# A change to a kernel

A Trainium2 kernel in raw Bass. Each change is traced through the code before it is run; then its result is given, and at the end why.

## The inputs

From the reference program:

~~~python
kernel_name = 'mk_recurrent_d2_jaxref_r8_ea5fa5'
~~~

The reference program's inputs, by name, type and shape:

~~~text
L0_attn_x: float32 [2, 512, 512]
L0_ffn_gate_w: float32 [512, 8]
L0_ffn_up_w: float32 [512, 1024]
L0_ffn_down_w: float32 [1024, 512]
L0_ffn_fc1_w: float32 [512, 256]
L0_ffn_fc2_w: float32 [256, 512]
L0_ffn_expert_w: float32 [256, 256]
L0_ffn_ln_gamma: float32 [512]
L0_ffn_ln_beta: float32 [512]
L1_attn_norm_w: float32 [512]
L1_attn_in_proj_w: float32 [18560, 512]
L1_attn_conv_w: float32 [10240, 4]
L1_attn_conv_b: float32 [10240]
L1_attn_dt_bias: float32 [128]
L1_attn_A_log: float32 [128]
L1_attn_Dp: float32 [128]
L1_attn_gnorm_w: float32 [8192]
L1_attn_out_proj_w: float32 [512, 8192]
L1_ffn_gate_q: int32 [1792, 512]
L1_ffn_gate_s: float32 [1792, 4]
L1_ffn_up_q: int32 [1792, 512]
L1_ffn_up_s: float32 [1792, 4]
L1_ffn_down_q: int32 [512, 1792]
L1_ffn_down_s: float32 [512, 14]
~~~

## The kernel

This version passes the check below. Parts that the changes do not touch are left out, as marked.

~~~python
from contextlib import ExitStack
import concourse.bass as bass
from concourse import mybir
F32 = mybir.dt.float32
U32 = mybir.dt.uint32
I32 = mybir.dt.int32
F32R = mybir.dt.float32r
ALU = mybir.AluOpType
ACT = mybir.ActivationFunctionType
P = 128
T = 1024
NT = T // P
D = 512
# ... lines 14 to 16 left out
TB = SEQ // P
TOPK = 6
# ... lines 19 to 44 left out
def chain_on(eng, sem):
    n = [0]
    def link(ins):
        n[0] += 1
        ins.then_inc(sem, 1)
        eng.wait_ge(sem, n[0])
    return link
# ... lines 52 to 55 left out
def layer0(nc, a, x1, x1_mv, ident, x1_dram, x1_stored, table):
    with ExitStack() as ctx:
# ... lines 58 to 78 left out
        shifted = sb("shifted", [P, 2, TOPK, D])
        mixed = sb("mixed", [P, TB, D])
        routed = latT
        z = power
        raw = shifted[:].rearrange("p i j d -> p (i j d)")
        dft = raw[:, 0:KD * D].rearrange("p (k n) -> p k n", k=KD)
        upw = raw[:, KD * D:].rearrange("p (k n) -> p k n", k=KD)
        fc1w = mixed[:, 0:KD * LAT // D, :].rearrange("p a d -> p (a d)").rearrange("p (k n) -> p k n", k=KD)
# ... lines 87 to 94 left out
        top = sb("top", [P, NT, 8])
        delay = sb("delay", [P, NT, 8], U32)
        at = sb("at", [P, NT, 8], U32)
        negmax = sb("negmax", [P, NT])
        wexp = sb("wexp", [P, NT, 8])
        wsum = sb("wsum", [P, NT])
        wrec = sb("wrec", [P, NT])
# ... lines 102 to 108 left out
        dft_split = sem("dft_split")
        up_hi_ready = sem("up_hi_ready")
# ... lines 111 to 116 left out
        dve_chain = sem("dve_chain")
# ... lines 118 to 126 left out
        topk_ready = sem("topk_ready")
        weights_ready = sem("weights_ready")
        gathered = [sem(f"gathered{i}") for i in range(2)]
        mixed_ready = sem("mixed_ready")
# ... lines 131 to 173 left out
        def _(pe):
# ... lines 175 to 186 left out
            pe.wait_ge(dft_split, 2)
            pe.wait_ge(xn_lo_ready, NT)
            for n in range(NB):
# ... lines 190 to 207 left out
                    mm.then_inc(pe_a, 1)
                pe.wait_ge(idft_down_loaded, 32)
                for t in range(TB):
                    i = d_corr(n, t)
                    turn(dve_took, i)
                    for k in range(KD):
                        mm = nc.tensor.matmul(ps_d[:, i % 4, :], power[:, k, t * P:(t + 1) * P],
                                              idft[:, k, :], start=(k == 0), stop=(k == KD - 1))
                    mm.then_inc(pe_d, 1)
                pe.wait_ge(dft_split, 4)
                for m in range(KL):
                    i = a_lat(n, m)
                    turn(act_took, i)
                    for k in range(KD):
                        at = slice(m * P, (m + 1) * P)
                        mm = three_passes(nc, ps_a[:, i % 4, :], fc1w_hi[:, k, at], fc1w_lo[:, k, at],
                                          xnT_hi[:, k, cols], xnT_lo[:, k, cols], k == 0, k == KD - 1)
                    mm.then_inc(pe_a, 1)
                for t in range(TB):
                    i = d_log(n, t)
                    turn(dve_took, i)
                    for k in range(KD):
                        at = slice(n * SEQ + t * P, n * SEQ + (t + 1) * P)
                        mm = three_passes(nc, ps_d[:, i % 4, 0:NE], xnT_hi[:, k, at], xnT_lo[:, k, at],
                                          gatew_hi[:, k, :], gatew_lo[:, k, :], k == 0, k == KD - 1)
                    mm.then_inc(pe_d, 1)
                pe.wait_ge(act_took, a_lat(n, KL - 1) + 1)
                for m in range(KL):
                    i = a_exo(n, m)
                    for k in range(KL):
                        mm = nc.tensor.matmul(ps_a[:, i % 4, :], expw[:, k, m * P:(m + 1) * P],
                                              latT[:, k, :], start=(k == 0), stop=(k == KL - 1))
                    mm.then_inc(pe_a, 1)
                pe.wait_ge(squared, (n + 1) * KU)
                for t in range(TB):
                    i = d_shared(n, t)
                    turn(dve_took, i)
                    for k in range(KU):
                        mm = nc.tensor.matmul(ps_d[:, i % 4, :], hid[:, k, t * P:(t + 1) * P],
                                              downw[:, k, :], start=(k == 0), stop=(k == KU - 1))
                    mm.then_inc(pe_d, 1)
                    j = a_rout(n, t)
                    pe.wait_ge(act_took, max(a_exo(n, KL - 1) + 1, j - 3))
                    for k in range(KL):
                        mm = nc.tensor.matmul(ps_a[:, j % 4, :], exoT[:, k, t * P:(t + 1) * P],
                                              fc2w[:, k, :], start=(k == 0), stop=(k == KL - 1))
                    mm.then_inc(pe_a, 1)
        def up_hi(act, k):
            nc.scalar.activation(upw_hi[:, k, :], upw[:, k, :], ACT.Copy).then_inc(up_hi_ready, 1)
        @block.scalar
        def _(act):
            act.wait_ge(var_ready, NT)
            nc.scalar.activation(std[:], mv[:, :, 1], ACT.Sqrt).then_inc(std_ready, 1)
            act.wait_ge(dft_loaded, 16)
            nc.scalar.activation(dft_hi[:], dft, ACT.Copy).then_inc(dft_split, 1)
            for t in range(NT):
                act.wait_ge(pe_a, t + 1)
                nc.scalar.activation(xnT_hi[:, :, t * P:(t + 1) * P],
                                     ps_a[:, t % 4, :].rearrange("p (k c) -> p k c", k=KD),
                                     ACT.Copy).then_inc(act_took, 1)
            act.wait_ge(up_loaded, 16)
            for k in range(2):
                up_hi(act, k)
            for n in range(NB):
                for m in range(KD):
                    i = a_dft(n, m)
                    act.wait_ge(pe_a, i + 1)
                    if n:
                        act.wait_ge(x1_ready, (n - 1) * TB + m + 1)
                    nc.scalar.activation(power[:, m, :], ps_a[:, i % 4, :], ACT.Square).then_inc(act_took, 1)
                    if n == 0 and m + 2 < KD:
                        up_hi(act, m + 2)
                if n == 0:
                    act.wait_ge(small_loaded, 64)
                    nc.scalar.activation(fc1w_hi[:], fc1w, ACT.Copy).then_inc(up_hi_ready, 1)
                    nc.scalar.activation(gatew_hi[:], gatew[:], ACT.Copy).then_inc(up_hi_ready, 1)
                    act.wait_ge(table_stored, 32 * NT)
                for m in range(KU):
                    i = a_up(n, m)
                    act.wait_ge(pe_a, i + 1)
# ... lines 288 to 293 stand in the diff
                    nc.scalar.activation(latT[:, m, :], ps_a[:, i % 4, :], ACT.Copy).then_inc(act_took, 1)
                for m in range(KL):
# ... lines 296 to 306 stand in the diff
                        i = a_rout(n, t)
                        act.wait_ge(pe_a, i + 1)
                        act.wait_ge(dve_took, d_log(n, TB - 1) + 1)
                        if t >= 2:
                            act.wait_ge(z_ready, g - 1)
                        nc.scalar.activation(routed[:, t % 2, :], ps_a[:, i % 4, :], ACT.Copy,
                                             scale=rsum[:, g:g + 1]).then_inc(act_took, 1)
                    if t >= 2:
                        act.wait_ge(affine_ready, g - 1)
                        nc.scalar.activation(z[:, t - 2, :], z[:, t - 2, :], ACT.Silu).then_inc(silu_ready, 1)
                    if 1 <= t <= TB:
                        act.wait_ge(zvar_ready, g)
                        nc.scalar.activation(zstd[:, g - 1:g], zmv[:, g - 1, 1:2], ACT.Sqrt).then_inc(zstd_ready, 1)
        @block.vector
        def _(dve):
            link = chain_on(dve, dve_chain)
            def xn_rest(t):
                c = slice(t * P, (t + 1) * P)
                dve.wait_ge(act_took, t + 1)
                nc.vector.tensor_tensor(xnT_lo[:, :, c], ps_a[:, t % 4, :].rearrange("p (k c) -> p k c", k=KD),
                                        xnT_hi[:, :, c].bitcast(F32), ALU.subtract).then_inc(xn_lo_ready, 1)
            for t in range(NT):
                dve.wait_ge(x_loaded[t], 16)
                link(nc.vector.bn_stats(stats[:, t, :], x1[:, t, :]))
                link(nc.vector.bn_aggr(mv[:, t, :], stats[:, t, :]))
                nc.vector.tensor_scalar(mv[:, t, 1:2], mv[:, t, 1:2], EPS, None, ALU.add).then_inc(var_ready, 1)
            dve.wait_ge(std_ready, 1)
            link(nc.vector.reciprocal(rstd[:], std[:]))
            for t in range(NT):
                nc.vector.tensor_scalar(xn[:, t, :], x1[:, t, :], mv[:, t, 0:1], rstd[:, t:t + 1],
                                        ALU.subtract, ALU.mult).then_inc(xn_ready, 1)
                if t >= 2:
                    xn_rest(t - 2)
            for t in (NT - 2, NT - 1):
                xn_rest(t)
            for k in range(KD):
# ... lines 343 to 348 stand in the diff
                    g, i = n * TB + t, d_corr(n, t)
                    dve.wait_ge(pe_d, i + 1)
                    link(nc.vector.max(top[:, g, :], ps_d[:, i % 4, :]))
                    nc.vector.max_index(delay[:, g, :], top[:, g, :], ps_d[:, i % 4, :]).then_inc(dve_took, 1)
                    dve.wait_ge(dve_took, i + 1)
# ... lines 354 to 379 stand in the diff
                        i = d_shared(n, t)
                        dve.wait_ge(pe_d, i + 1)
                        dve.wait_ge(act_took, a_rout(n, t) + 1)
                        nc.vector.tensor_tensor(z[:, t, :], ps_d[:, i % 4, :], routed[:, t % 2, :],
                                                ALU.add).then_inc(z_ready, 1)
                        dve.wait_ge(z_ready, g + 1)
                        nc.vector.bn_stats(zstats[:, g, :], z[:, t, :]).then_inc(dve_took, 1)
                        dve.wait_ge(dve_took, i + 1)
                        link(nc.vector.bn_aggr(zmv[:, g, :], zstats[:, g, :]))
                        nc.vector.tensor_scalar(zmv[:, g, 1:2], zmv[:, g, 1:2], EPS, None,
                                                ALU.add).then_inc(zvar_ready, 1)
                    if 1 <= t <= TB:
                        u = g - 1
                        dve.wait_ge(zstd_ready, u + 1)
                        link(nc.vector.reciprocal(zrstd[:, u:u + 1], zstd[:, u:u + 1]))
                        link(nc.vector.scalar_tensor_tensor(z[:, t - 1, :], z[:, t - 1, :], zmv[:, u, 0:1], gamma[:],
                                                            ALU.subtract, ALU.mult))
                        nc.vector.scalar_tensor_tensor(z[:, t - 1, :], z[:, t - 1, :], zrstd[:, u:u + 1], beta[:],
                                                       ALU.mult, ALU.add).then_inc(affine_ready, 1)
                    if t >= 2:
                        u = g - 2
                        dve.wait_ge(silu_ready, u + 1)
                        dve.wait_ge(mixed_ready, u + 1)
                        link(nc.vector.tensor_tensor(mixed[:, t - 2, :], mixed[:, t - 2, :], z[:, t - 2, :], ALU.mult))
                        nc.vector.tensor_tensor(x1[:, u, :], x1[:, u, :], mixed[:, t - 2, :],
                                                ALU.add).then_inc(x1_ready, 1)
                        dve.wait_ge(x1_ready, u + 1)
                        link(nc.vector.bn_stats(stats[:, u, :], x1[:, u, :]))
                        link(nc.vector.bn_aggr(x1_mv[:, u, :], stats[:, u, :]))
        @block.gpsimd
        def _(pool):
            pool.wait_ge(dft_split, 1)
            nc.gpsimd.tensor_tensor(dft_lo[:], dft, dft_hi[:].bitcast(F32), ALU.subtract).then_inc(dft_split, 1)
            pool.wait_ge(up_hi_ready, KD + 1)
            nc.gpsimd.tensor_tensor(fc1w_lo[:], fc1w, fc1w_hi[:].bitcast(F32), ALU.subtract).then_inc(dft_split, 1)
            pool.wait_ge(up_hi_ready, KD + 2)
            nc.gpsimd.tensor_tensor(gatew_lo[:], gatew[:], gatew_hi[:].bitcast(F32),
                                    ALU.subtract).then_inc(dft_split, 1)
            for n in range(NB):
                for m in range(KU):
                    pool.wait_ge(act_took, a_up(n, m) + 1)
                    nc.gpsimd.tensor_tensor(hid[:, m, :], hid[:, m, :], hid[:, m, :], ALU.mult).then_inc(squared, 1)
                for t in range(TB):
                    g = n * TB + t
                    pool.wait_ge(table_stored, 32 * NT)
                    pool.wait_ge(topk_ready, g + 1)
                    if g >= 2:
                        pool.wait_ge(mixed_ready, g - 1)
                    for j in range(TOPK):
                        nc.gpsimd.indirect_dma_start(
                            shifted[:, g % 2, j, :], None, table.rearrange("r (c o) -> (r c) o", o=1),
                            bass.IndirectOffsetOnAxis(ap=at[:, g, j:j + 1], axis=0)).then_inc(gathered[g % 2], 16)
class Weights:
    def __init__(self, sem, sb):
        self.raw = sb("w_raw", [P, 2, 2 * KD * P])
        self.hi = sb("w_hi", [P, 2, 2 * KD * P], F32R)
        self.lo = sb("w_lo", [P, 2, 2 * KD * P], F32R)
        self.stage = sb("g_stage", [P, 4, D])
        self.loaded = [sem(f"w_loaded{b}") for b in range(2)]
        self.hi_ready, self.lo_ready = sem("w_hi_ready"), sem("w_lo_ready")
        self.g_stored = [sem(f"g_stored{i}") for i in range(4)]
def layer1_inputs(nc, a, xn, mv, x1_stored, ident, ones, h_hi, h_lo, group_dram, acs_dram, g_dram, weights):
    with ExitStack() as ctx:
        sem = Sems(nc, ctx)
        def sb(name, shape, dt=F32):
            return ctx.enter_context(nc.sbuf_tensor(name, shape, dt))
        var_eps = sb("m_var_eps", [P, NT])
        std = sb("m_std", [P, NT])
        rstd = sb("m_rstd", [P, NT])
        meansq = sb("m_meansq", [P, NT])
        rms = sb("m_rms", [P, NT])
        rrms = sb("m_rrms", [P, NT])
        normw = sb("m_normw", [P, KD])
        wdt = sb("m_wdt", [P, KD, HEADS])
        wdt_hi = sb("m_wdt_hi", [P, KD, HEADS], F32R)
        wdt_lo = sb("m_wdt_lo", [P, KD, HEADS], F32R)
        dtb = sb("m_dtb", [P, 1])
        alog = sb("m_alog", [P, 1])
        aexp = sb("m_aexp", [P, 1])
        dt = sb("m_dt", [P, T])
# ... lines 460 to 488 left out
        dve_chain = sem("m_dve_chain")
# ... lines 490 to 623 left out
        def act_step_terms(act):
            for n in range(NB):
                act.wait_ge(dt_proj, n + 1)
                nc.scalar.activation(v[:, n, :], ps[:, 4 + n, :], ACT.Identity, bias=dtb[:, 0:1]).then_inc(v_ready, 1)
# ... lines 628 to 630 left out
            for n in range(NB):
                act.wait_ge(act_chain, n + 1)
                nc.scalar.activation(e[:, n, :], rest[:, n, :], ACT.Exp, scale=-1.0).then_inc(act_chain, 1)
            nc.scalar.activation(aexp[:], alog[:], ACT.Exp).then_inc(aexp_ready, 1)
            for n in range(NB):
                act.wait_ge(act_chain, NB + n + 1)
                nc.scalar.activation(u1[:, n, :], e[:, n, :], ACT.Identity, bias=ones[:, 0:1]).then_inc(u1_ready, 1)
# ... lines 638 to 641 left out
        def act_decay(act, n):
            for t in range(n * TB, (n + 1) * TB):
                act.wait_ge(acs_ready, t + 1)
                last = acs[:, (t + 1) * P - 1:(t + 1) * P]
                ins = nc.scalar.activation(decay[:, t * P:(t + 1) * P], acs[:, t * P:(t + 1) * P], ACT.Exp,
                                           bias=last, scale=-1.0)
            ins.then_inc(decay_ready, 1)
            for i, t in enumerate((n * TB + 1, n * TB + 2)):
                ins = nc.scalar.activation(lastdecay[:, 2 * n + i:2 * n + i + 1],
                                           acs[:, (t + 1) * P - 1:(t + 1) * P], ACT.Exp)
            ins.then_inc(decay_ready, 1)
        def dve_rest(n):
            nc.vector.wait_ge(u1_ready, n + 1)
            nc.vector.scalar_tensor_tensor(rest[:, n, :], u1[:, n, :], -1.0, e[:, n, :], ALU.add,
                                           ALU.subtract).then_inc(rest_ready, 1)
        def dve_dt(link, n):
# ... lines 658 to 660 left out
            link(dve.scalar_tensor_tensor(rest[:, n, :], v[:, n, :], 0.0, rest[:, n, :], ALU.max, ALU.subtract))
            dve.wait_ge(ln_ready, n + 1)
            dve.tensor_tensor(dt[:, c], rest[:, n, :], u1[:, n, :], ALU.add).then_inc(dt_ready, 1)
            dve.wait_ge(dt_ready, n + 1)
            dve.wait_ge(aexp_ready, 1)
            link(dve.tensor_scalar(step, dt[:, c], aexp[:, 0:1], -1.0, ALU.mult, ALU.mult))
            dve.wait_ge(ones_ready, 1)
            for t in range(TB):
                at = slice((n * TB + t) * P, (n * TB + t + 1) * P)
                dve.tensor_tensor_scan(acs[:, at], ones[:], step[:, t * P:(t + 1) * P], 0.0, ALU.mult,
                                       ALU.add).then_inc(acs_ready, 1)
        def dve_decay(n):
            dve, c = nc.vector, slice(n * SEQ, (n + 1) * SEQ)
            dve.wait_ge(decay_ready, 2 * (n + 1))
            dve.tensor_tensor(decay[:, c], decay[:, c], dt[:, c], ALU.mult).then_inc(dd_ready, 1)
            for i in (2 * n, 2 * n + 1):
                dve.tensor_scalar(diag[:, i, :], ident[:], lastdecay[:, i:i + 1], None,
                                  ALU.mult).then_inc(dd_ready, 1)
# ... lines 679 to 698 left out
        def dve_groups(dve, m, n):
            h = half_at(m, n)
            for k in (2, 3):
                for part in range(2):
# ... lines 703 to 705 left out
                    nc.vector.scalar_tensor_tensor(dst, ps[:, 2 * (k % 2) + part, :], gu_s[:, m, part, k:k + 1], dst,
                                                   ALU.mult, ALU.add).then_inc(group_added, 1)
        def dve_inner(dve, m, n):
# ... lines 709 to 714 left out
            nc.vector.tensor_tensor(gated(m) if n == 0 else inner1[:, m, :], sum_a(n, 0), sum_a(n, 1),
                                    ALU.mult).then_inc(inner_ready[n], 1)
        def dve_scale_down(dve, i):
            dve.wait_ge(d_loaded[i % 3], 32 * (i // 3 + 1))
            nc.vector.tensor_tensor(d_w[:, i % 3, :], d_q[:, i % 2, :], d_w[:, i % 3, :],
                                    ALU.mult).then_inc(d_scaled, 1)
        def dve_turned(dve, t):
# ... lines 722 to 726 left out
            if t:
# ... lines 728 to 733 left out
                nc.vector.tensor_tensor(hw[:, s % 2], ps[:, 6 + s % 2, :].rearrange("p (k c) -> p k c", k=KD),
                                        normw[:].unsqueeze(2).to_broadcast((P, KD, P)), ALU.mult).then_inc(hw_ready, 1)
# ... lines 736 to 892 left out
        def _(dve):
            link = chain_on(dve, dve_chain)
            nc.vector.tensor_scalar(var_eps[:], mv[:, :, 1], EPS, None, ALU.add).then_inc(var_ready, 1)
            dve.wait_ge(std_ready, 1)
            link(nc.vector.reciprocal(rstd[:], std[:]))
            dve.wait_ge(x1_stored, 16 * NT)
            for t in range(2):
                nc.vector.tensor_scalar(xn[:, t, :], xn[:, t, :], mv[:, t, 0:1], rstd[:, t:t + 1],
                                        ALU.subtract, ALU.mult).then_inc(xn_ready, 1)
            link(nc.vector.tensor_tensor(meansq[:], rstd[:], rstd[:], ALU.mult))
            link(nc.vector.tensor_tensor(meansq[:], meansq[:], mv[:, :, 1], ALU.mult))
            nc.vector.tensor_scalar(meansq[:], meansq[:], EPS, None, ALU.add).then_inc(meansq_ready, 1)
            for t in range(2, NT):
                nc.vector.tensor_scalar(xn[:, t, :], xn[:, t, :], mv[:, t, 0:1], rstd[:, t:t + 1],
                                        ALU.subtract, ALU.mult).then_inc(xn_ready, 1)
                if t == 2:
                    dve.wait_ge(rms_ready, 1)
                    nc.vector.reciprocal(rrms[:], rms[:]).then_inc(rrms_ready, 1)
# ... lines 911 to 915 left out
            for m in range(KI):
# ... lines 917 to 925 left out
                if m in (2, 3):
                    dve_dt(link, m - 2)
# ... lines 928 to 939 left out
        def _(pool):
# ... lines 941 to 945 left out
            def add_sums(m, n):
                for part in range(2):
                    pool.wait_ge(group_added, 4 * half_at(m, n) + 2 + part + 1)
                    nc.gpsimd.tensor_tensor(sum_a(n, part), sum_a(n, part), sum_b[:, 2 * n + part, :],
                                            ALU.add).then_inc(sum_ready, 1)
# ... lines 951 to 988 left out
    before, after = ("Y", "X") if k < BC_SLOT else ("X", "Y")
# ... lines 990 to 1003 left out
def mixer(nc, a, acc, ident, ones, h_hi, h_lo, group_dram, acs_dram, x1_dram, g_dram, weights, out):
    with ExitStack() as ctx:
# ... lines 1006 to 1150 left out
        def product(eng, tensor_tensor, t):
            eng.wait_ge(op_took, (UNITS - NB + t // TB) * TB + t % TB + 1)
            eng.wait_ge(back[t // TB], 32)
            tensor_tensor(acc[:, t, :], acc[:, t, :], ffn_b(t), ALU.mult).then_inc(product_ready, 1)
        def dve_total(dve, t):
            dve.wait_ge(product_ready, t + 1)
            dve.wait_ge(back[t // TB], 32)
            nc.vector.tensor_tensor(acc[:, t, :], acc[:, t, :], x1_b[:, t % TB, :], ALU.add).then_inc(out_ready, 1)
# ... lines 1159 to 1328 left out
        def act_diff(act, v, k, first=False):
            if not first:
                act.wait_ge(done["DIAG"], v.u * KC + k - 1)
            for h in (2 * k, 2 * k + 1):
                act.wait_ge(rows_loaded[h % 4], 16 * (v.u * (HG // 4) + h // 4 + 1))
                for i in range(TB):
                    c = slice(i * P, (i + 1) * P)
                    ins = nc.scalar.activation(lm[:, h % 4, c], rows[:, h % 4, c], ACT.Relu,
                                               bias=steps[:, v.b, 2, i, h:h + 1], scale=-1.0)
                ins.then_inc(diff_ready, 1)
        def act_exps(act, v, k):
            for h in (2 * k, 2 * k + 1):
                act.wait_ge(diff_ready, v.at(HG, h))
                nc.scalar.activation(lm[:, h % 4, :], lm[:, h % 4, :], ACT.Exp, scale=-1.0).then_inc(exp_ready, 1)
        def act_scale(act, v, k, first=False):
            if not first:
                act.wait_ge(took["OFF"], v.u * KC + k - 1)
            for h in (2 * k, 2 * k + 1):
                e = h % 2
                nc.scalar.activation(scale[e * HP:(e + 1) * HP, k % 2, :], rows[e * HP:(e + 1) * HP, h % 4, P:],
                                     ACT.Exp).then_inc(scale_ready, 1)
        def act_tap(act, v, i, src):
# ... lines 1351 to 1355 left out
            nc.scalar.activation(cv[:, i % 2, :], src, ACT.Identity,
                                 bias=par[:, v.b, 40 + j:41 + j],
# ... lines 1358 to 1428 left out
        def dve_state(dve, v, k, src, c):
# ... lines 1430 to 1436 left out
            for e in range(2):
                h, cols = 2 * k + e, slice(e * HP, (e + 1) * HP)
                ins = nc.vector.scalar_tensor_tensor(
                    state[:, k % 2, c, cols], state[:, k % 2, c - 1, cols], cdecay[:, v.b, c - 1, h:h + 1],
                    src[:, c * P + e * HP:c * P + (e + 1) * HP], ALU.mult, ALU.add)
            ins.then_inc(state_chain if c == 1 else took["ST"], 1)
        def dve_turn(dve, v, k, src):
# ... lines 1444 to 1446 left out
            nc.vector.tensor_tensor(hdd[:, k % 2].rearrange("p c (h e) -> p c h e", h=2), by_head[:, 0:TB - 1],
                                    steps[:, v.b, 1, 0:TB - 1, pair].unsqueeze(3).to_broadcast((P, TB - 1, 2, HP)),
                                    ALU.mult)
            nc.vector.tensor_tensor(hdt[:, k % 2].rearrange("p c (h e) -> p c h e", h=2), by_head,
                                    steps[:, v.b, 0, :, pair].unsqueeze(3).to_broadcast((P, TB, 2, HP)),
                                    ALU.mult).then_inc(took["T"], 1)
        def dve_conv(dve, v, i, src, d):
# ... lines 1454 to 1459 left out
            nc.vector.scalar_tensor_tensor(dst, src[:, 0:SEQ - d], par[:, v.b, 4 * j + 3 - d:4 * j + 4 - d],
                                           dst, ALU.mult, ALU.add).then_inc(conv_chain if d < 3 else took["H"], 1)
        def dve_silu(dve, v, i, th):
            dve.wait_ge(th_ready, v.at(NCONV, i))
            nc.vector.scalar_tensor_tensor(conv_tile(v, i), th, 1.0, cv[:, i % 2, :], ALU.add,
                                           ALU.mult).then_inc(tile_ready, 1)
        def dve_gate(dve, v, k, src):
            dve.wait_ge(tg_ready, v.at(KC, k))
            nc.vector.scalar_tensor_tensor(gate[:, k, :], tg[:], 1.0, src, ALU.add, ALU.mult).then_inc(took["G"], 1)
        def dve_cb(dve, v, src):
            dve.wait_ge(done["CB"], v.at(1, 0))
            nc.vector.tensor_tensor(cbt[:, v.b], src.rearrange("p (c i) -> p c i", c=TB),
                                    mask[:].unsqueeze(1).to_broadcast((P, TB, P)), ALU.mult).then_inc(took["CB"], 1)
# ... lines 1473 to 1475 left out
        def dve_skip(dve, v):
            dve.wait_ge(par_loaded[v.b], 48 * (v.g + 1))
            nc.vector.tensor_scalar(skip4[:, v.b], par[:, v.b, 50:58], 4.0, None, ALU.mult).then_inc(skip_ready, 1)
        def dve_y_lo(dve, un, k):
            dve.wait_ge(sq_ready, un.at(KC, k))
            nc.vector.scalar_tensor_tensor(y_lo[:, k % 2, :], bank(un, ("DIAG", 0, k)), par[:, un.b, 58 + k:59 + k],
                                           y_hi[:, k % 2, :].bitcast(F32), ALU.mult,
                                           ALU.subtract).then_inc(y_lo_ready, 1)
        def dve_ssq(dve, v, src):
            dve.wait_ge(ssq_done, v.at(1, 0))
            nc.vector.tensor_scalar(meansq[:], src[:, 3 * P:3 * P + TB], 1.0 / CG, 256 * EPS, ALU.mult,
                                    ALU.add).then_inc(ssq_took, 1)
        def dve_rrms(dve, v):
            dve.wait_ge(rms_ready, v.at(1, 0))
            nc.vector.reciprocal(rrms[:], rms[:]).then_inc(rrms_ready, 1)
            dve.wait_ge(rrms_ready, v.at(1, 0))
            dve.wait_ge(op_done, v.at(KC, KC - 1))
        def dve_out_tile(dve, v, t):
            nc.vector.scalar_tensor_tensor(acc[:, v.b * TB + t, :], ps_o[:, t, :], rrms[:, t:t + 1],
                                           acc[:, v.b * TB + t, :], ALU.mult, ALU.add).then_inc(op_took, 1)
# ... lines 1496 to 1499 left out
        def dve_yoff(dve, un, k):
            dve.wait_ge(done["OFF"], un.at(KC, k))
            dve.wait_ge(scale_ready, un.at(HG, 2 * k + 1))
            nc.vector.tensor_tensor(yoff[:], bank(un, ("OFF", 0, k))[:, 0:3 * P], scale[:, k % 2, :],
                                    ALU.mult).then_inc(took["OFF"], 1)
        def dve_y_skip(dve, un, k):
# ... lines 1506 to 1508 left out
            nc.vector.scalar_tensor_tensor(y, hid[:, k, :], skip4[:, un.b, k:k + 1], y, ALU.mult,
                                           ALU.add).then_inc(y_chain, 1)
        def dve_y_carried(dve, un, k):
# ... lines 1512 to 1514 left out
            nc.vector.tensor_tensor(y, y, yoff[:], ALU.add).then_inc(y_chain, 1)
        def dve_y_gated(dve, un, k):
            y = bank(un, ("DIAG", 0, k))
            dve.wait_ge(y_chain, (un.u * KC + k) * 2 + 2)
            nc.vector.tensor_tensor(y, y, gate[:, k, :], ALU.mult).then_inc(y_ready, 1)
# ... lines 1520 to 1593 left out
        def pool_sum(pool, un, k):
# ... lines 1595 to 1599 left out
            nc.gpsimd.tensor_tensor(ssq[:], sq[:, 0, :] if k == 1 else ssq[:], sq[:, k % 2, :],
                                    ALU.add).then_inc(ssq_ready, 1)
        def pool_m(pool, v, k):
            pool.wait_ge(took["CB"], v.at(1, 0))
            for h in (2 * k, 2 * k + 1):
                pool.wait_ge(exp_ready, v.at(HG, h))
                nc.gpsimd.tensor_tensor(lm[:, h % 4, :], lm[:, h % 4, :], cbt[:, v.b].rearrange("p c i -> p (c i)"),
                                        ALU.mult).then_inc(m_ready, 1)
# ... lines 1608 to 1745 left out
~~~

## The check

Each version is built for the chip and then run in the instruction-level simulator with its race detector on. The run must end, and the outputs must be finite and agree with the reference within bounds. A version can fail by a data race, a semaphore race, a deadlock, NaN or inf, wrong values, a read of memory that it has not written, or a refusal by the build. The simulator fills memory that was never written with NaN and refuses most reads of bytes that still belong to an earlier tile.

## Change 1, to the kernel above

~~~diff
--- before.py
+++ after.py
@@ -288,6 +288,11 @@
                     if n:
                         act.wait_ge(pe_d, d_shared(n - 1, TB - 1) + 1)
                     nc.scalar.activation(hid[:, m, :], ps_a[:, i % 4, :], ACT.Relu).then_inc(act_took, 1)
+                for t in range(TB):
+                    g = n * TB + t
+                    act.wait_ge(topk_ready, g + 1)
+                    nc.scalar.activation(wexp[:, g, 0:TOPK], top[:, g, 0:TOPK], ACT.Exp, bias=negmax[:, g:g + 1],
+                                         accum_out=wsum[:, g:g + 1]).then_inc(weights_ready, 1)
                 for m in range(KL):
                     i = a_lat(n, m)
                     act.wait_ge(pe_a, i + 1)
@@ -296,11 +301,6 @@
                     i = a_exo(n, m)
                     act.wait_ge(pe_a, i + 1)
                     nc.scalar.activation(exoT[:, m, :], ps_a[:, i % 4, :], ACT.Copy).then_inc(act_took, 1)
-                for t in range(TB):
-                    g = n * TB + t
-                    act.wait_ge(topk_ready, g + 1)
-                    nc.scalar.activation(wexp[:, g, 0:TOPK], top[:, g, 0:TOPK], ACT.Exp, bias=negmax[:, g:g + 1],
-                                         accum_out=wsum[:, g:g + 1]).then_inc(weights_ready, 1)
                 for t in range(TB + 2):
                     g = n * TB + t
                     if t < TB:
@@ -343,6 +343,20 @@
                 dve.wait_ge(up_hi_ready, k + 1)
                 nc.vector.tensor_tensor(upw_lo[:, k, :], upw[:, k, :], upw_hi[:, k, :].bitcast(F32),
                                         ALU.subtract).then_inc(up_lo_ready, 1)
+            def mix(n, t):
+                g = n * TB + t
+                dve.wait_ge(weights_ready, g + 1)
+                link(nc.vector.reciprocal(wrec[:, g:g + 1], wsum[:, g:g + 1]))
+                link(nc.vector.tensor_scalar(wexp[:, g, 0:TOPK], wexp[:, g, 0:TOPK], wrec[:, g:g + 1], None,
+                                             ALU.mult))
+                dve.wait_ge(gathered[g % 2], 16 * TOPK * (g // 2 + 1))
+                link(nc.vector.tensor_scalar(mixed[:, t, :], shifted[:, g % 2, 0, :], wexp[:, g, 0:1], None, ALU.mult))
+                for j in range(1, TOPK):
+                    add = nc.vector.scalar_tensor_tensor(mixed[:, t, :], shifted[:, g % 2, j, :], wexp[:, g, j:j + 1],
+                                                         mixed[:, t, :], ALU.mult, ALU.add)
+                    if j < TOPK - 1:
+                        link(add)
+                add.then_inc(mixed_ready, 1)
             dve.wait_ge(rows_loaded, 48)
             for n in range(NB):
                 for t in range(TB):
@@ -354,26 +368,16 @@
                     link(nc.vector.tensor_tensor(at[:, g, :], delay[:, g, :], rowbase[:, g, :], ALU.add))
                     nc.vector.tensor_scalar(negmax[:, g:g + 1], top[:, g, 0:1], -1.0, None,
                                             ALU.mult).then_inc(topk_ready, 1)
+                mix(n, 0)
+                mix(n, 1)
                 for t in range(TB):
                     g, i = n * TB + t, d_log(n, t)
                     dve.wait_ge(pe_d, i + 1)
                     link(nc.vector.max(topl[:, g, :], ps_d[:, i % 4, 0:NE]))
                     nc.vector.tensor_tensor(rsum[:, g:g + 1], topl[:, g, 0:1], topl[:, g, 1:2],
                                             ALU.add).then_inc(dve_took, 1)
-                for t in range(TB):
-                    g = n * TB + t
-                    dve.wait_ge(weights_ready, g + 1)
-                    link(nc.vector.reciprocal(wrec[:, g:g + 1], wsum[:, g:g + 1]))
-                    link(nc.vector.tensor_scalar(wexp[:, g, 0:TOPK], wexp[:, g, 0:TOPK], wrec[:, g:g + 1], None,
-                                                 ALU.mult))
-                    dve.wait_ge(gathered[g % 2], 16 * TOPK * (g // 2 + 1))
-                    link(nc.vector.tensor_scalar(mixed[:, t, :], shifted[:, g % 2, 0, :], wexp[:, g, 0:1], None, ALU.mult))
-                    for j in range(1, TOPK):
-                        add = nc.vector.scalar_tensor_tensor(mixed[:, t, :], shifted[:, g % 2, j, :], wexp[:, g, j:j + 1],
-                                                             mixed[:, t, :], ALU.mult, ALU.add)
-                        if j < TOPK - 1:
-                            link(add)
-                    add.then_inc(mixed_ready, 1)
+                mix(n, 2)
+                mix(n, 3)
                 for t in range(TB + 2):
                     g = n * TB + t
                     if t < TB:
~~~

### Trace

1. Hunks, in order.
 - ACT gains, before the `a_lat` copies, the loop over `g` that reads `top` and `negmax`, writes `wexp` and `wsum`, and increments `weights_ready`.
 - ACT loses that loop from its place after the `a_exo` copies.
 - DVE gains `mix(n, t)`, touching `wrec`, `wexp`, `shifted[:, g % 2]`, `mixed[:, t, :]`, `weights_ready`, `gathered` and `mixed_ready`.
 - DVE calls `mix(n, 0)` and `mix(n, 1)` after the `d_corr` loop and before the `d_log` loop.
 - DVE calls `mix(n, 2)` and `mix(n, 3)` after `d_log`, where the old block stood. No shape or allocation changes.

2. Are the operands of the moved exps ready? `top[:, g]` is complete before `negmax`, whose instruction increments `topk_ready`; ACT waits for `g + 1`. For n=0 the values are 1 to 4, and for n=1 they are 5 to 8. `wexp` and `wsum` are per-g columns, so nothing is reused. DVE then reads them behind `weights_ready >= g + 1`. This closes.

3. Can the moved exps stall ACT against PE? ACT now needs topk 4 before the first `a_lat` copy. PE issues `d_corr` before `a_lat`, and each `d_corr` needs only `dve_took` and the power and IDFT operands. DVE reaches all four `d_corr` turns before any `mix`. PE can therefore finish `d_corr` without the later ACT copies. No cycle here.

4. Can the moved mixes stall DVE? `mix(0, 0)` needs `weights_ready >= 1` and `gathered[0] >= 96`; `mix(0, 1)` needs `weights_ready >= 2` and `gathered[1] >= 96`. Pool reaches gathers 0 and 1 after `act_took` covers `a_up`, `table_stored`, and topk 1 and 2. None of these depends on `d_log`. Gather 2 needs `mixed_ready >= 1`, given by mix 0; gather 3 needs 2. For n=1, gather 4 needs 3 and gather 5 needs 4, both given in batch 0. DVE does not wait for PE's `d_log` inside mix 0 or 1. `routed` still waits for `d_log(n, TB - 1) + 1`. No deadlock.

5. Are the counts of `gathered` sound? Slot 0 reaches 96 for g=0, 192 for g=2, 288 for g=4 and 384 for g=6. Gather 2 starts only after `mixed_ready >= 1`, hence after mix 0 consumed the 96. The full total is waited each time, as the Trainium skill's DMA page requires for all data to have landed. This closes for both slots.

6. Does the name `at` collide? PE's local `at = slice(...)` is inside PE's function. `mix` does not use `at`, and `g`, `j` and `add` are local to it. No build trouble follows.

7. Who else owns the bytes of `mixed`? `fc1w = mixed[:, 0:KD * LAT // D, :]` is a view of `mixed`. It begins at slot 0, so `mix(0, 0)` writes bytes of `fc1w` whatever `LAT` is. The line fixing `LAT` is left out, so whether slot 1 also overlaps stays open; slot 0 suffices.

8. Who reads `fc1w`? ACT reads it in `activation(fc1w_hi[:], fc1w, ...)`, and Pool in `tensor_tensor(fc1w_lo[:], fc1w, fc1w_hi..., ALU.subtract).then_inc(dft_split, 1)`, which raises `dft_split` to 3. `gatew_lo` raises it to 4. PE waits `dft_split >= 4` before `a_lat`.

9. How was the old write ordered? DVE entered `mix` after `pe_d` for `d_log(0, 3)`, whose matmuls follow PE's wait on `dft_split >= 4`. A second route existed: ACT's exps came after `a_lat` copies that wait for `pe_a`, again behind the same PE wait. Both routes proved that Pool had finished reading `fc1w`.

10. What orders it now, for n=0 t=0? The first write is `tensor_scalar(mixed[:, t, :], shifted[:, 0, 0, :], ...)`. Its DVE waits are `weights_ready >= 1` and `gathered[0] >= 96`. The ACT route: the exp follows `fc1w_hi` on ACT's strict FIFO, so ACT's own read is covered. It waits for `topk_ready >= 1`, which comes from `d_corr`; the printed `d_corr` matmuls precede PE's `dft_split >= 4`. So this route proves nothing about Pool's read.

11. Does the gather route prove it? Pool issues the gather after `fc1w_lo`, `gatew_lo` and the squares in program order. The intervening Pool waits are on `act_took`, `table_stored` and `topk_ready`; none is on `dft_split` or `squared`. The gather's completion says its own data landed. The GPSIMD page of the Trainium skill says consecutive Pool instructions are no barrier between Q7 cores: a core can still be in instruction N while another is in a later one. The cores' shares of `fc1w_lo` are then not proved finished by the DMA completion. The kernel's `link` waits after same-engine instructions likewise treat position in the queue as insufficient for a dependence.

12. Could another printed line close it? PE's earlier `dft_split >= 2` covers `dft_lo` and one more count only in number; the first increments are `dft_hi` and `dft_lo`, so 2 excludes `fc1w_lo`. `up_hi_ready >= KD + 1` concerns the source `fc1w_hi`. `idft_down_loaded`, `table_stored` and `rows_loaded` have their issuing lines left out, and nothing printed ties them to `dft_split` 3. The route remains open.

13. Is `shifted` itself safe under gather 0? Its raw `dft` and `upw` readers are covered: `d_corr` follows `dft_split >= 2`, and DVE's `upw_lo` subtractions precede topk. That timing is unchanged. For n=1, `mixed` no longer holds live `fc1w`, and its last DVE use is ahead of `x1_ready` waits.

14. Forecast: no deadlock, count or build fault is found. The weak place is DVE's write of `mixed[:, 0, :]` in batch 0 against Pool's read of `fc1w`; the PE ordering was removed by both moves. In practice Pool probably finishes long before, so values may survive, yet a race detector following completions would report it. The doubt is whether it counts Pool's queue order into the gather as enough. A data race is the likeliest first failure.

Verdict before the run: it fails with a data race (chance of passing: 38 in 100).

### Result

The version failed with a data race.

~~~text
RaceCondition: Single-core race (core 0)
WRITE(mixed) without proper synchronization with prior op READ(mixed) which is Pool instruction #7, but this WRITE is only synchronized with Pool instructions through #6.
Prior Instruction I-1492 :  PL TensorTensor wait:S[up_hi_ready]>=5 out=[dt.float32r@fc1w_lo_set:[[1024, 128], [1, 1024]]] in=[dt.float32@mixed_set:[[2048, 128], [1, 1024]], dt.float32@fc1w_hi_set:[[1024, 128], [1, 1024]]] op=AluOpType.subtract  update:S[dft_split]++1
Current Instruction I-1093 : DVE TensorScalarPtr wait:S[gathered0]>=96 out=[dt.float32@mixed_set:[[2048, 128], [1, 512]]] in=[dt.float32@shifted_set:[[6144, 128], [1, 512]], dt.float32@wexp_set:[[64, 128], [1, 1]]] op0=AluOpType.mult reverse0=False op1=AluOpType.bypass reverse1=False apply_transpose=False is_tensor_scalar_addr=False is_scalar_tensor_tensor=False is_tensor_tensor_scan=False negate_second_output=False  update:S[dve_chain]++1
~~~

## Trying a fix

Step 10 found this, and step 11 kept it open: I-1093, waiting on `gathered0` at 96, writes `mixed` while I-1492, Pool #7 making `fc1w_lo`, may still read `fc1w`; Pool is covered only through #6. The early mixes need PE's bound, `dft_split` at 4, on DVE itself.

~~~diff
--- before.py
+++ after.py
@@ -369,4 +369,5 @@
                     nc.vector.tensor_scalar(negmax[:, g:g + 1], top[:, g, 0:1], -1.0, None,
                                             ALU.mult).then_inc(topk_ready, 1)
+                dve.wait_ge(dft_split, 4)
                 mix(n, 0)
                 mix(n, 1)
~~~

Count 4 includes the increment of `fc1w_lo`, and Pool ran that after `up_hi_ready` 5, so ACT's read is covered too. The wait stands before both early mixes and covers slots 0 and 1. All four increments come from ACT and Pool work that needs nothing of DVE after `d_corr`; the old `d_log` route needed the same count, so no cycle appears. The remaining risk is a second overlap hidden by the first race, in left-out lines. Chance of passing: 90 in 100.

The patched version passed the check.

The run confirms that DVE's wait on `dft_split` clears the race and exposes no other; the patched version was not run on a chip. It cures the fault with slightly more order than needed: 3 already counts `fc1w_lo`, while 4 also awaits `gatew_lo`. Both early mixes stay, but the first mix's `wrec` and `wexp` work can no longer overlap Pool's two subtractions. The same wait could stand just before the first write of `mixed`.

## Why change 1 failed

The rule comes from the message and the GPSIMD page of the Trainium skill: with no wait on an earlier Pool instruction or explicit drain between, neither a later Pool instruction's start nor the completion of a DMA issued after it proves to the checker that the earlier one has finished. Whether a chip is exposed too is not run. Before the change, DVE's `pe_d` wait for `d_log` supplied the order, behind PE's wait.

The trace in hindsight. The forecast was right. Steps 7 to 11 decided it: the alias, the reader, the two lost routes through PE, and the gather that proves nothing about Pool's read. One detail is false: step 11's list of the Pool waits between `fc1w_lo` and the gather omits `pool.wait_ge(up_hi_ready, KD + 2)`. ACT raises that count, so the conclusion stands. Step 7 left open whether slot 1 overlaps; the message shows 1024 elements per partition against slots of 512, so slots 0 and 1 both do, and the patched version's wait precedes both writes. Step 12 left the issuing lines of `table_stored`, `rows_loaded` and `idft_down_loaded` open; the report shows that no hidden route covers the pair. Step 14's doubt about queue order is settled: the checker does not accept it. Its "Pool probably finishes long before" was a guess and is not run.

To carry over. When a block that writes a buffer moves ahead of waits, list every view of that buffer and trace each earlier reader's completion to the new write. To the checker, a DMA issued later on Pool's queue is not proof that a Pool compute instruction before it, not yet waited for, has finished.
